# A change to a kernel

A Trainium2 kernel in raw Bass. Each change is traced through the code before it is run; then its result is given, and at the end why.

## The inputs

From the reference program:

~~~python
kernel_name = 'mk_adj_ffn_d4_adj_r2_3319c2'
~~~

The reference program's inputs, by name, type and shape:

~~~text
x: float32 [1354, 128]
adj: float32 [1354, 1354]
L0_gnn_W: float32 [128, 128]
L0_ffn_ln_w: float32 [128]
L0_ffn_ln_b: float32 [128]
L0_ffn_W: float32 [128, 128]
L0_ffn_b: float32 [128]
L1_gnn_W: float32 [128, 128]
L1_gnn_b: float32 [128]
L1_ffn_ln1_w: float32 [128]
L1_ffn_ln2_w: float32 [128]
L1_ffn_wq: float32 [128, 128]
L1_ffn_wk: float32 [64, 128]
L1_ffn_wv: float32 [64, 128]
L1_ffn_wo: float32 [128, 128]
L1_ffn_router_w: float32 [8, 128]
L1_ffn_w1: float32 [8, 341, 128]
L1_ffn_w2: float32 [8, 128, 341]
L1_ffn_w3: float32 [8, 341, 128]
L2_gnn_W: float32 [128]
L2_ffn_router_w1: float32 [128, 64]
L2_ffn_router_b1: float32 [64]
L2_ffn_router_w2: float32 [64, 6]
L2_ffn_router_b2: float32 [6]
L2_ffn_expert_w1: float32 [6, 128, 128]
L2_ffn_expert_b1: float32 [6, 128]
L2_ffn_expert_w2: float32 [6, 128, 128]
L2_ffn_expert_b2: float32 [6, 128]
L2_ffn_expert_w3: float32 [6, 128, 128]
L2_ffn_expert_b3: float32 [6, 128]
L3_gnn_W: float32 [128, 128]
L3_ffn_Wr: float32 [128, 8]
L3_ffn_br: float32 [8]
L3_ffn_W1: float32 [8, 128, 128]
L3_ffn_b1: float32 [8, 128]
L3_ffn_g1: float32 [8, 128]
L3_ffn_be1: float32 [8, 128]
L3_ffn_m1: float32 [8, 128]
L3_ffn_v1: float32 [8, 128]
L3_ffn_W2: float32 [8, 128, 128]
L3_ffn_b2: float32 [8, 128]
L3_ffn_g2: float32 [8, 128]
L3_ffn_be2: float32 [8, 128]
L3_ffn_m2: float32 [8, 128]
L3_ffn_v2: float32 [8, 128]
L3_ffn_Wo: float32 [8, 128, 128]
L3_ffn_bo: float32 [8, 128]
~~~

## The kernel

This version passes the check below. Parts that the changes do not touch are left out, as marked.

~~~python
from contextlib import ExitStack
import numpy as np
import concourse.bass as bass
from concourse import mybir
F32 = mybir.dt.float32
F32R = mybir.dt.float32r
ALU = mybir.AluOpType
ACT = mybir.ActivationFunctionType
AX = mybir.AxisListType
P = 128
T = 1354
NT = -(-T // P)
TP = NT * P
GROUPS = [range(4 * g, min(4 * g + 4, NT)) for g in range(-(-NT // 4))]
NG = len(GROUPS)
WIDTH = [P * len(g) for g in GROUPS]
COLS = [slice(512 * g, 512 * g + WIDTH[g]) for g in range(NG)]
FG = [range(3 * g, min(3 * g + 3, NT)) for g in range(-(-NT // 3))]
NF = len(FG)
FCOLS = [slice(P * g[0], P * (g[-1] + 1)) for g in FG]
EPS_LN = 1e-5
ITERS = 30
HID = 3 * P
# ... lines 24 to 28 left out
HEADS, KV_HEADS, HD = 4, 2, 32
# ... lines 30 to 50 left out
def expert_slots(eng, experts, lag, work, after=None):
# ... lines 52 to 57 left out
        if after and n in after:
# ... lines 59 to 67 left out
def build(nc, d, out, adj_lo_dram):
    ctx = ExitStack()
    with ctx:
        def sb(name, shape, dt=F32):
            return ctx.enter_context(nc.sbuf_tensor(name, shape, dt))
        def sem(name):
            return ctx.enter_context(nc.semaphore(name))
        adj_hi = sb("adj_hi", [P, NT, TP], F32R)
        adj_lo = sb("adj_lo", [P, NT, TP], F32R)
        x = sb("x", [P, TP])
        xn = sb("xn", [P, TP])
        split_hi = sb("split_hi", [P, TP], F32R)
        split_lo = sb("split_lo", [P, TP], F32R)
        R = [sb(f"work{i}", [P, TP]) for i in range(5)]
        ident = sb("ident", [P, P])
        ident_r = sb("ident_r", [P, P], F32R)
        ones = sb("ones", [P, P])
# ... lines 85 to 106 left out
        k_pad = sb("k_pad", [P, 1])
        mxc = sb("mxc", [P, NT * HEADS, NG])
# ... lines 109 to 113 left out
        second = sb("second", [P, NT, 8])
        score = sb("score", [P, NT, 8])
        wgt = sb("wgt", [P, NT, 8])
        descend = sb("descend", [P, 8])
        rt = sb("rt", [P, 6, NT])
        w_raw = R[0][:, 0:2 * HID]
        w_hi = [sb(f"w_hi{i}", [P, 2 * HID], F32R) for i in range(2)]
        w_lo = [sb(f"w_lo{i}", [P, 2 * HID], F32R) for i in range(2)]
# ... lines 122 to 127 stand in the diff
        par3 = sb("par3", [P, 4, 8])
        bn = sb("bn", [P, 10, 8])
        r2_w1 = sb("r2_w1", [P, P])
        r2_hi = sb("r2_hi", [P, P], F32R)
        r2_lo = sb("r2_lo", [P, P], F32R)
        r2_b1 = sb("r2_b1", [P, 1])
        r2_w2 = sb("r2_w2", [P, 8])
        r2_b2 = sb("r2_b2", [P, 8])
# ... lines 136 to 153 left out
        PS = [ctx.enter_context(nc.psum_tensor(f"bank{b}", [P, 512], F32)) for b in range(8)]
# ... lines 155 to 159 left out
        s_adj_out = sem("adj_lo_stored")
# ... lines 161 to 196 left out
        s_tt = sem("operand_transposed")
        s_thi = sem("operand_hi_ready")
        s_tlo = sem("operand_lo_ready")
        s_small2 = sem("small2_loaded")
# ... lines 201 to 208 left out
        s_vc = sem("v_copied")
        s_qr = sem("q_roped")
        s_qh = sem("q_hi_ready")
        s_ql = sem("q_lo_ready")
        s_kr = sem("k_roped")
        s_kh = sem("k_hi_ready")
        s_kl = sem("k_lo_ready")
        s_stack = sem("qk_stacked")
        s_mx = sem("scores_for_max")
        s_mxr = sem("scores_reduced")
        s_m = sem("max_ready")
        s_mt = sem("max_transposed")
        s_mrow = sem("max_rows_placed")
        s_sc = sem("scores_ready")
        s_e = sem("exp_ready")
# ... lines 224 to 229 stand in the diff
        s_lgp = sem("router_product")
        s_lg = sem("logits_shifted")
        s_ex = sem("router_exp")
        s_wgt = sem("expert_weights_ready")
        s_hid = sem("router_hidden_product")
        s_hidc = sem("router_hidden_ready")
        s_m2 = sem("top2_difference")
# ... lines 237 to 260 left out
        QS = [adj_lo[:, h, :] for h in range(HEADS)]
        KS = [adj_lo[:, HEADS + v, :] for v in range(KV_HEADS)]
        QH, QL, KHL = (adj_lo[:, HEADS + KV_HEADS + n, :] for n in range(3))
        VA = R[0][:].rearrange("p (t v c) -> p t v c", v=KV_HEADS, c=2 * HD)
# ... lines 265 to 267 left out
        MT = R[4][:, 0:512].rearrange("p (t h c) -> p t h c", h=HEADS, c=HD)
        HB = [[R[1 + j][:, 512 * b:512 * b + 512] for j in range(3)] for b in range(2)]
        SB = [R[4][:, 512 * b:512 * b + 512] for b in range(2)]
        SMALL2 = [(a_w, "a_w"), (a_ln1, "a_ln1"), (a_ln2, "a_ln2"), (a_wo, "a_wo"), (a_router, "a_router"), (mask_f, "mask"),
                  (k_pad, "k_pad"), (descend, "descend"), (par2, "par2"), (bn, "bn"), (r2_w1, "r2_w1"), (r2_b1, "r2_b1"),
                  (r2_w2, "r2_w2"), (r2_b2, "r2_b2"), (r3_w, "r3_w"), (r3_b, "r3_b"), (b3, "b3")]
        def max_pieces(g, h):
            for t in GROUPS[g]:
                for c in range(g + 1):
                    yield t, 512 * c, (512 if c < g else (t - 4 * g + 1) * P), c
# ... lines 278 to 283 stand in the diff
        for g in range(NG):
            for h in range(HEADS):
                ahead = list(max_pieces(g + 1, h)) if g + 1 < NG else []
                steps = list(key_steps(g))
                for n, step in enumerate(steps):
                    schedule.append(("key", g, h, step))
                    take = len(ahead) // (len(steps) - n)
                    schedule += [("max", g + 1, h, piece) for piece in ahead[:take]]
                    ahead = ahead[take:]
                schedule.append(("head", g, h, None))
            if g + 1 < NG:
                schedule.append(("rows", g + 1, 0, None))
        block = ctx.enter_context(nc.Block())
        @block.sync
        def _(sp):
            for t, src in ((ident, "ident"), (f0_wt, "f0_wt"), (f0_lnw, "f0_lnw"), (f0_lnb, "f0_lnb"), (f0_b, "f0_b")):
                sp.dma_start(t[:], d[src]).then_inc(s_small, 16)
            sp.dma_start(x[:].rearrange("p (t c) -> p t c", c=P),
                         d["x"].rearrange("(t p) c -> p t c", p=P)).then_inc(s_x, 16)
            for k in range(NT):
                if k >= 4:
                    sp.wait_ge(s_adj_lo, k - 3)
                sp.dma_start(R[k % 4][:], d["adj_t"][k * P:(k + 1) * P, :]).then_inc(s_adj[k % 4], 16)
            for t, src in ((gnn_w, "gnn_w"), (l1_bias, "l1_bias"), (l2_scale, "l2_scale")):
# ... lines 308 to 332 stand in the diff
            sp.wait_ge(s_adj_out, 16)
            sp.wait_ge(s_tt, 2 * NG)
            moe_up(0)
            sp.wait_ge(s_mlo, 1)
            moe_up(1)
            with sp.Fori(0, E1 // 2 - 1) as i:
                for s in range(2):
                    sp.wait_ge(s_mlo, i * 2 + (s + 2))
                    moe_up(i * 2 + (s + 2))
                    sp.wait_ge(s_my, i * 6 + 3 * (s + 1))
                    moe_down(i * 2 + (s + 2), s)
                    sp.dma_start(adj_lo[:, bass.ds(i * 2 + s, 1), :].bitcast(F32), adj_lo_dram[:, bass.ds(i * 2 + s, 1), :]).then_inc(s_reload, 16)
            sp.dma_start(adj_lo[:, E1 - 2:NT, :].bitcast(F32), adj_lo_dram[:, E1 - 2:NT, :]).then_inc(s_reload, 16)
            for n, experts, src in ((0, E2, "l2_w"), (1, E3, "l3_w")):
                sems = s_exp[n]
                loaded = (sems["even_loaded"], sems["odd_loaded"])
                def load(e, s):
                    sp.dma_start(w2[s].rearrange("p (a n) -> p a n", a=1), d[src][:, bass.ds(e, 1), :]).then_inc(loaded[s], 16)
                if n == 0:
                    sp.wait_ge(s_my, NG * E1)
                else:
                    sp.wait_ge(s_exp[0]["product3"], 3 * E2)
                load(0, 0)
                load(1, 1)
                with sp.Fori(0, experts // 2 - 1) as i:
                    for s in range(2):
                        sp.wait_ge(sems["product3"], i * 6 + 3 * (s + 1))
                        load(i * 2 + (s + 2), s)
        @block.tensor
        def _(pe):
            mm = nc.tensor.matmul
            pe.wait_ge(s_consts, 2)
            for k in range(NT):
                pe.wait_ge(s_adj_hi, k + 1)
                pe.wait_ge(s_adj_lo, k + 1)
                for g in range(NG):
                    mm(PS[g][:, 0:WIDTH[g]], ones_r[:], adj_hi[:, k, COLS[g]], start=(k == 0), stop=False)
                    last = mm(PS[g][:, 0:WIDTH[g]], ones_r[:], adj_lo[:, k, COLS[g]], start=False, stop=(k == NT - 1))
            last.then_inc(s_deg_row, 1)
            pe.wait_ge(s_f0_m, 2)
            mm(PS[7][:, 0:P], mean_w[:], f0_m[:], start=True, stop=True)
            mm(PS[7][:, P:2 * P], f0_lnb_b[:], f0_wt[:], start=True, stop=True).then_inc(s_f0_mm, 1)
            pe.wait_ge(s_deg_sb, 1)
            for t in range(NT):
                last = mm(PS[6][:, t:t + 1], R[4][0:1, t * P:(t + 1) * P], ones[0:1, 0:1], start=True, stop=True)
# ... lines 378 to 397 left out
            def tile_product(k, c, first, end):
                dst = PS[c][:, 0:WIDTH[c]]
                mm(dst, tile(split_hi, k), adj_hi[:, k, COLS[c]], start=first, stop=False)
                mm(dst, tile(split_hi, k), adj_lo[:, k, COLS[c]], start=False, stop=False)
                return mm(dst, tile(split_lo, k), adj_hi[:, k, COLS[c]], start=False, stop=end)
            def self_product(k, stop=False):
                dst = tile(PS[k // 4], k % 4)
                mm(dst, tile(split_hi, k), ident_r[:], start=False, stop=False)
                return mm(dst, tile(split_lo, k), ident_r[:], start=False, stop=stop)
            def mix(q, w):
                for g in range(NG):
                    pe.wait_ge(s_aggt, NG * q + g + 1)
                    for t in GROUPS[g]:
                        dst = tile(PS[3 + g], t % 4)
                        if w is None:
                            last = nc.tensor.transpose(dst, tile(R[1], t), ident[:])
                        else:
                            last = mm(dst, tile(R[1], t), gnn_w[:, w, :], start=True, stop=True)
# ... lines 416 to 420 left out
            def slot(place, count, valid):
                if valid(2):
                    g = place(2)
                    pe.wait_ge(s_h2, count(2))
                    for n, t in enumerate(FG[g]):
                        last = nc.tensor.transpose(tile(PS[g], n), tile(R[0], t), ident[:])
                    last.then_inc(s_tr, 1)
                if valid(1):
                    g = place(1)
                    pe.wait_ge(s_ht, count(1))
                    for n, t in enumerate(FG[g]):
                        last = mm(tile(PS[NF + g], n), tile(R[2], t), f0_m[:], start=True, stop=True)
# ... lines 433 to 436 left out
            def transpose_operand(n):
                for g in range(NG):
# ... lines 439 to 441 left out
                    last.then_inc(s_tt, 1)
            def three(dst, a_hi, a_lo, b_hi, b_lo, start=True, stop=True):
                mm(dst, a_hi, b_hi, start=start, stop=False)
                mm(dst, a_hi, b_lo, start=False, stop=False)
                return mm(dst, a_lo, b_hi, start=False, stop=stop)
            transpose_operand(0)
            pe.wait_ge(s_wlo, 1)
            for g in range(NG):
                pe.wait_ge(s_tlo, NG if g == 1 else g + 1)
                if g == 2:
                    pe.wait_ge(s_kr, 1)
                banks = (0, 1, 2) if g == 1 else (3, 4, 5)
                for n, b in enumerate(banks):
                    w = slice(P * n, P * (n + 1))
                    last = three(PS[b][:, 0:WIDTH[g]], a_whi[:, w], a_wlo[:, w], split_hi[:, COLS[g]], split_lo[:, COLS[g]])
                last.then_inc(s_q, 1)
                if g == 2:
                    pe.wait_ge(s_vc, 1)
                for t in GROUPS[g]:
# ... lines 461 to 470 stand in the diff
                pe.wait_ge(s_e, n + 1)
                mm(PS[5 + (g * HEADS + h) % 2][0:2 * HD, o:WIDTH[g]], VA[:, kt, h // 2, :], PT[n % 3][:, 0:WIDTH[g] - o],
                   start=first_key, stop=last_key).then_inc(s_pv, 1)
            for kind, g, h, item in schedule:
                if kind == "max":
# ... lines 476 to 481 stand in the diff
                        last = mm(dst[:, width - P:width], ident_r[:], mask[:, 0:P], start=False, stop=True)
                    last.then_inc(s_mx, 1)
                    n_max += 1
                elif kind == "rows":
                    pe.wait_ge(s_m, g + 1)
                    for t in GROUPS[g]:
                        last = nc.tensor.transpose(tile(PS[7], t % 4), R[4][:, (t % 4) * P:(t % 4 + 1) * P], ident[:])
                    last.then_inc(s_mt, 1)
                elif kind == "key":
# ... lines 491 to 496 stand in the diff
                    diagonal = kt >= 4 * g
                    last = mm(dst[:, 0:WIDTH[g] - o], KS[h // 2][:, kt * P:(kt + 1) * P], QS[h][:, 512 * g + o:512 * g + WIDTH[g]],
                              start=True, stop=not diagonal)
                    if diagonal:
                        last = mm(dst[:, 0:P], ident_r[:], mask[:, P:2 * P], start=False, stop=True)
                    last.then_inc(s_sc, 1)
                    if kt == 0 and n_head >= 2:
# ... lines 504 to 511 left out
            for g in range(NG):
                pe.wait_ge(s_y, g + 1)
                if g == 0:
                    pe.wait_ge(s_mxr, n_max)
                for t in GROUPS[g]:
                    last = mm(tile(PS[g], t % 4), tile(YT, t), a_wo[:], start=True, stop=True)
# ... lines 518 to 523 left out
            def moe(unit):
                up, down = unit(0), unit(-1)
                if up:
# ... lines 527 to 529 left out
                    for j in range(3):
                        wait_count(pe, s_mh, up.n * 3 + (j - 1))
                        for b in (0, 2):
                            w = slice(HID * (b // 2) + P * j, HID * (b // 2) + P * (j + 1))
                            last = three(PS[b + (up.parity + j) % 2][:, 0:WIDTH[g]], w_hi[s][:, w], w_lo[s][:, w], split_hi[:, COLS[g]], split_lo[:, COLS[g]])
                        last.then_inc(s_mp, 1)
                if down:
# ... lines 537 to 541 left out
                    for t in GROUPS[g]:
                        for j in range(3):
                            last = mm(tile(PS[4 + down.parity], t % 4), tile(HB[down.parity][j], t % 4), w2[s][:, j * P:(j + 1) * P],
# ... lines 545 to 551 left out
            def bias_slots(n, experts):
                def transposed(g):
# ... lines 554 to 556 left out
                    for t in GROUPS[g]:
                        last = mm(PS[7][0:experts, (t % 4) * P:(t % 4 + 1) * P], wgt[:, t, 0:experts], ident[:], start=True, stop=True)
                    last.then_inc(s_wt, 1)
                def product(g):
# ... lines 561 to 563 left out
                    for t in GROUPS[g]:
                        last = mm(tile(PS[6], t % 4), R[3][0:experts, t * P:(t + 1) * P], b3[0:experts, n, :], start=True, stop=True)
# ... lines 566 to 572 left out
            def expert_layer(n, experts):
                sems = s_exp[n]
                def work(unit):
                    one, two, three_ = unit(0), unit(-1), unit(-2)
                    if one:
                        if one.group == 0:
                            pe.wait_ge(sems["w1_lo"], one.expert + 1)
                        three(PS[one.parity][:, 0:WIDTH[one.group]], w_hi[one.slot][:, 0:P], w_lo[one.slot][:, 0:P],
                              split_hi[:, COLS[one.group]], split_lo[:, COLS[one.group]]).then_inc(sems["product1"], 1)
                    if two:
                        pe.wait_ge(sems["hidden1"], two.n + 1)
                        mm(PS[2 + two.parity][:, 0:WIDTH[two.group]], w2[two.slot][:, P:2 * P], HB[two.parity][0][:, 0:WIDTH[two.group]],
                           start=True, stop=True).then_inc(sems["product2"], 1)
                    if three_:
                        pe.wait_ge(sems["hidden2"], three_.n + 1)
                        wait_count(pe, sems["accumulated"], three_.n - 1)
                        for t in GROUPS[three_.group]:
                            last = mm(tile(PS[4 + three_.parity], t % 4), tile(HB[three_.parity][1], t % 4), w2[three_.slot][:, 2 * P:3 * P],
# ... lines 591 to 597 left out
            for g in range(NG):
                three(PS[3 + g][:, 0:WIDTH[g]], r2_hi[:], r2_lo[:], split_hi[:, COLS[g]], split_lo[:, COLS[g]]).then_inc(s_hid, 1)
            for t in range(NT):
                if t % 4 == 0:
                    pe.wait_ge(s_hidc, t // 4 + 1)
                last = mm(PS[6][:, t * 8:t * 8 + E2], R[1][0:64, t * P:(t + 1) * P], r2_w2[0:64, 0:E2], start=True, stop=True)
# ... lines 604 to 615 left out
        def _(act):
# ... lines 617 to 621 left out
            for k in range(NT):
                act.wait_ge(s_adj[k % 4], 16 * (k // 4 + 1))
                nc.scalar.activation(adj_hi[:, k, :], R[k % 4][:], ACT.Copy).then_inc(s_adj_hi, 1)
            act.wait_ge(s_deg_row, 1)
            for g in range(NG):
                ins = nc.scalar.activation(R[4][0:1, COLS[g]], PS[g][0:1, 0:WIDTH[g]], ACT.Copy)
            ins.then_inc(s_deg_sb, 1)
            def hi_part(n):
                for g in range(NG):
                    act.wait_ge(s_feat, NG * n + g + 1)
                    nc.scalar.activation(split_hi[:, COLS[g]], R[0][:, COLS[g]], ACT.Copy).then_inc(s_hi, 1)
            def copy_aggregate(q):
                for g in range(NG):
                    act.wait_ge(s_agg, NG * q + g + 1)
                    if q == 2:
                        ins = nc.scalar.activation(R[1][:, COLS[g]], PS[g][:, 0:WIDTH[g]], ACT.Identity, scale=l2_scale[:, 0:1])
                    else:
                        ins = nc.scalar.activation(R[1][:, COLS[g]], PS[g][:, 0:WIDTH[g]], ACT.Copy)
                    ins.then_inc(s_aggt, 1)
            hi_part(0)
            copy_aggregate(0)
            for g in range(NG):
                act.wait_ge(s_relu, g + 1)
# ... lines 645 to 650 stand in the diff
                    c = FCOLS[place(3)]
                    act.wait_ge(s_h1, count(3))
                    nc.scalar.activation(R[1][:, c], R[0][:, c], ACT.Sigmoid, scale=1 / GAIN).then_inc(s_sg, 1)
                if valid(4):
                    c = FCOLS[place(4)]
                    act.wait_ge(s_h, count(4))
                    nc.scalar.activation(R[1][:, c], R[0][:, c], ACT.Tanh, scale=1 / GAIN).then_inc(s_t, 1)
                if valid(2):
                    g = place(2)
# ... lines 660 to 665 stand in the diff
                act.wait_ge(s_pre, g + 1)
                nc.scalar.activation(R[2][:, COLS[g]], R[2][:, COLS[g]], ACT.Tanh).then_inc(s_tanh1, 1)
            def squares(n):
                for g in range(NG):
                    if n == 0:
                        act.wait_ge(s_xn, g + 1)
                    else:
                        act.wait_ge(s_x2, g + 1)
# ... lines 674 to 676 left out
            def operand_hi(n):
                for g in range(NG):
                    act.wait_ge(s_tt, NG * n + g + 1)
                    nc.scalar.activation(split_hi[:, COLS[g]], PS[g][:, 0:WIDTH[g]], ACT.Copy).then_inc(s_thi, 1)
            act.wait_ge(s_small2, 16 * len(SMALL2))
            nc.scalar.activation(a_whi[:], a_w[:], ACT.Copy, scale=a_ln1[:, 0:1])
            nc.scalar.activation(a_rhi[:], a_router[:], ACT.Copy, scale=a_ln2[:, 0:1])
            nc.scalar.activation(r2_hi[:], r2_w1[:], ACT.Copy)
# ... lines 685 to 690 stand in the diff
                act.wait_ge(s_kr, g + 1)
                nc.scalar.activation(KHL[0:64, COLS[g]], R[2][0:64, COLS[g]], ACT.Copy).then_inc(s_kh, 1)
                act.wait_ge(s_v, g + 1)
# ... lines 694 to 699 stand in the diff
                act.wait_ge(s_pv, keys_before(g, h) + len(list(key_steps(g))))
                if h == 0 and g > 0:
                    act.wait_ge(s_y, g)
                bank = PS[5 + (g * HEADS + h) % 2]
                nc.scalar.activation(YT[HD * h:HD * (h + 1), COLS[g]], bank[0:HD, 0:WIDTH[g]], ACT.Copy)
                nc.scalar.activation(RL[HD * h:HD * (h + 1), 0:WIDTH[g]], bank[HD:2 * HD, 0:WIDTH[g]], ACT.Copy).then_inc(s_yl, 1)
            for kind, g, h, item in schedule:
                if kind == "head":
# ... lines 708 to 715 stand in the diff
                elif kind == "key":
                    kt, o = item
                    act.wait_ge(s_sc, n_key + 1)
                    if n_key >= 3:
                        act.wait_ge(s_pv, n_key - 2)
                    nc.scalar.activation(PT[n_key % 3][:, 0:WIDTH[g] - o], PS[3 + n_key % 2][:, 0:WIDTH[g] - o], ACT.Exp,
                                         scale=float(HD) ** -0.5).then_inc(s_e, 1)
                    n_key += 1
# ... lines 724 to 732 left out
            def split_moe(s, count):
                act.wait_ge(s_raw, count)
                nc.scalar.activation(w_hi[s][:], w_raw, ACT.Copy, scale=a_ln2[:, 0:1]).then_inc(s_mhi, 1)
            def moe(unit):
# ... lines 737 to 739 left out
                w = WIDTH[up.group]
# ... lines 741 to 752 left out
            def expert_layer(n, experts, after):
                sems = s_exp[n]
                def hidden(layer, u):
                    act.wait_ge(sems[f"product{layer}"], u.n + 1)
                    w = WIDTH[u.group]
# ... lines 758 to 769 left out
            def split_expert(n, s, count):
                sems = s_exp[n]
                act.wait_ge(sems["odd_loaded" if s else "even_loaded"], count)
                nc.scalar.activation(w_hi[s][:, 0:P], w2[s][:, 0:P], ACT.Copy).then_inc(sems["w1_hi"], 1)
            def transposed_weights(n, experts):
                def copy(g):
                    act.wait_ge(s_wt, NG * n + g + 1)
                    nc.scalar.activation(R[3][0:experts, COLS[g]], PS[7][0:experts, 0:WIDTH[g]], ACT.Copy).then_inc(s_wtc, 1)
# ... lines 778 to 780 left out
            for g in range(NG):
                act.wait_ge(s_hid, g + 1)
                nc.scalar.activation(R[1][:, COLS[g]], PS[3 + g][:, 0:WIDTH[g]], ACT.Relu, bias=r2_b1[:, 0:1]).then_inc(s_hidc, 1)
# ... lines 784 to 795 left out
        def _(pool):
# ... lines 797 to 803 left out
            nc.gpsimd.memset(ones[:], 1.0)
            link(nc.gpsimd.memset(mean_w[:], 1 / P))
            nc.gpsimd.memset(f0_lnb_b[:], 1.0).then_inc(s_consts, 1)
            def rstd(n, scale=None):
                for g in range(NG):
                    c = slice(GROUPS[g][0], GROUPS[g][-1] + 1)
# ... lines 810 to 819 left out
                    if isinstance(scale, float):
                        ins = nc.gpsimd.tensor_scalar(rss[:, c], rs[:, c], scale, None, ALU.mult)
                    else:
                        ins = nc.gpsimd.tensor_tensor(rss[:, c], rs[:, c], scale[:, c], ALU.mult)
# ... lines 824 to 826 left out
            for g in range(NG):
                c = slice(GROUPS[g][0], GROUPS[g][-1] + 1)
# ... lines 829 to 832 left out
            def slot(place, count, valid):
                if valid(1):
                    g = place(1)
                    c = slice(FG[g][0], FG[g][-1] + 1)
# ... lines 837 to 843 left out
                    nc.gpsimd.tensor_tensor(R[0][:, c], R[0][:, c], R[1][:, c], ALU.add).then_inc(s_h1, 1)
            recurrent_slots(pool, slot)
            rstd(2)
            def rms(n):
                for g in range(NG):
                    c = slice(GROUPS[g][0], GROUPS[g][-1] + 1)
                    pool.wait_ge(s_sq3, NG * n + g + 1)
                    link(nc.gpsimd.tensor_scalar(ssq[:, c], ssq[:, c], 1 / P, EPS_RMS, ALU.mult, ALU.add))
# ... lines 852 to 857 stand in the diff
                nc.gpsimd.tensor_tensor(bn[:, v, :], bn[:, v, :], power[:, 0:8], ALU.pow).then_inc(s_bnr, 1)
            rms(1)
            rstd(4)
            rstd(5)
            rstd(6, sinv)
            rstd(7)
        @block.vector
        def _(dve):
# ... lines 866 to 873 left out
            def norm_stats(src):
                for g in range(NG):
                    for t in GROUPS[g]:
                        ins = nc.vector.bn_stats(stats[:, t, :], tile(src, t))
# ... lines 878 to 881 left out
            def normalise(dst, n, ready, groups=GROUPS):
                for group in groups:
                    dve.wait_ge(s_rstd, NG * n + group[-1] // 4 + 1)
                    for t in group:
                        ins = nc.vector.tensor_scalar(tile(dst, t), tile(x, t), mv[:, t, 0:1], rss[:, t:t + 1], ALU.subtract, ALU.mult)
                    ins.then_inc(ready, 1)
            def lo_part(n):
                for g in range(NG):
                    dve.wait_ge(s_hi, NG * n + g + 1)
                    nc.vector.tensor_tensor(split_lo[:, COLS[g]], R[0][:, COLS[g]], split_hi[:, COLS[g]].bitcast(F32), ALU.subtract).then_inc(s_lo, 1)
            def operand_lo(n):
                for g in range(NG):
                    dve.wait_ge(s_thi, NG * n + g + 1)
                    nc.vector.tensor_tensor(split_lo[:, COLS[g]], PS[g][:, 0:WIDTH[g]], split_hi[:, COLS[g]].bitcast(F32), ALU.subtract).then_inc(s_tlo, 1)
            def times_rms(n):
                for g in range(NG):
                    dve.wait_ge(s_rms, NG * n + g + 1)
                    for t in GROUPS[g]:
                        ins = nc.vector.tensor_scalar(tile(R[0], t), tile(xn, t), rnorm[:, t:t + 1], None, ALU.mult)
                    ins.then_inc(s_tin, 1)
            def over(small, experts):
                return small.unsqueeze(2).to_broadcast([P, NT, experts])
            def softmax_begin(n, experts, bias):
                dve.wait_ge(s_lgp, n + 1)
                src = PS[6][:, 0:NT * 8].rearrange("p (t e) -> p t e", e=8)[:, :, 0:experts]
                l = lg[:, :, 0:experts]
                if bias is None:
                    link(nc.vector.tensor_copy(l, src))
                else:
                    link(nc.vector.tensor_tensor(l, src, bias[:, 0:experts].unsqueeze(1).to_broadcast([P, NT, experts]), ALU.add))
                link(nc.vector.tensor_reduce(rt[:, 0, :], l, AX.X, ALU.max))
                nc.vector.tensor_tensor(l, l, over(rt[:, 0, :], experts), ALU.subtract).then_inc(s_lg, 1)
            def softmax_end(n, experts):
# ... lines 915 to 918 left out
                link(nc.vector.tensor_tensor(p, p, over(rt[:, 1, :], experts), ALU.mult))
            def best(onehot, src, experts, value):
                sc = score[:, :, 0:experts]
                link(nc.vector.tensor_reduce(rt[:, value, :], src, AX.X, ALU.max))
                link(nc.vector.tensor_tensor(sc, src, over(rt[:, value, :], experts), ALU.is_equal))
                link(nc.vector.tensor_tensor(sc, sc, descend[:, 0:experts].unsqueeze(1).to_broadcast([P, NT, experts]), ALU.mult))
                link(nc.vector.tensor_reduce(rt[:, 0, :], sc, AX.X, ALU.max))
                link(nc.vector.tensor_tensor(onehot, sc, over(rt[:, 0, :], experts), ALU.is_equal))
            def top2(experts):
                f, s2, l, p = (b[:, :, 0:experts] for b in (first, second, lg, probs))
                best(f, p, experts, 2)
                link(nc.vector.scalar_tensor_tensor(l, f, -2.0, p, ALU.mult, ALU.add))
                best(s2, l, experts, 3)
            def accumulate(dst_bank, s, g):
                for t in GROUPS[g]:
                    ins = nc.vector.scalar_tensor_tensor(tile(x, t), tile(dst_bank, t % 4), wcol[s][:, t:t + 1], tile(x, t), ALU.mult, ALU.add)
                return ins
            def later_layers():
                dve.wait_ge(s_small2, 16 * len(SMALL2))
                dve.wait_ge(s_whi, 1)
                nc.vector.scalar_tensor_tensor(a_wlo[:], a_w[:], a_ln1[:, 0:1], a_whi[:].bitcast(F32), ALU.mult, ALU.subtract).then_inc(s_wlo, 1)
                nc.vector.scalar_tensor_tensor(a_rlo[:], a_router[:], a_ln2[:, 0:1], a_rhi[:].bitcast(F32), ALU.mult, ALU.subtract)
# ... lines 941 to 948 left out
                dve.wait_ge(s_adj_out, 16)
                for g in range(NG):
                    bq, br, bk = (0, 1, 2) if g == 1 else (3, 4, 5)
                    w, c = WIDTH[g], COLS[g]
                    dve.wait_ge(s_q, g + 1)
                    nc.vector.tensor_tensor(R[1][:, c], PS[bq][:, 0:w], R[3][:, c], ALU.mult)
                    link(nc.vector.tensor_tensor(R[2][:, c], PS[br][:, 0:w], R[4][:, c], ALU.mult))
                    nc.vector.tensor_tensor(R[1][:, c], R[1][:, c], R[2][:, c], ALU.add).then_inc(s_qr, 1)
                    nc.vector.tensor_tensor(k_scratch[:, 0:w], PS[bk][0:64, 0:w], R[3][0:64, c], ALU.mult)
                    dve.wait_ge(s_qr, g + 1)
                    link(nc.vector.tensor_tensor(R[2][0:64, c], PS[bk][64:128, 0:w], R[4][64:128, c], ALU.mult))
                    nc.vector.tensor_tensor(R[2][0:64, c], R[2][0:64, c], k_scratch[:, 0:w], ALU.add).then_inc(s_kr, 1)
                    dve.wait_ge(s_qh, g + 1)
# ... lines 962 to 971 stand in the diff
                finished = None
                def divide(g):
                    dve.wait_ge(s_yl, HEADS * (g + 1))
                    link(nc.vector.reciprocal(RL[:, 0:WIDTH[g]], RL[:, 0:WIDTH[g]]))
                    nc.vector.tensor_tensor(YT[:, COLS[g]], YT[:, COLS[g]], RL[:, 0:WIDTH[g]], ALU.mult).then_inc(s_y, 1)
                for kind, g, h, item in schedule:
                    if kind == "max":
                        t, k0, width, c = item
                        dve.wait_ge(s_mx, n_max + 1)
                        nc.vector.tensor_reduce(mxc[:, t * HEADS + h, c:c + 1], PS[n_max % 3][:, 0:width], AX.X, ALU.max).then_inc(s_mxr, 1)
                        n_max += 1
                    elif kind == "rows":
                        n = len(GROUPS[g]) * HEADS
                        dve.wait_ge(s_mxr, n_max)
                        link(nc.vector.tensor_reduce(m_neg[:, 0:n], mxc[:, 4 * g * HEADS:4 * g * HEADS + n, 0:g + 1], AX.X, ALU.max))
                        link(nc.vector.tensor_scalar(m_hi[:, 0:n], m_neg[:, 0:n], -1.0, None, ALU.mult))
# ... lines 988 to 990 left out
                        hi3 = m_hi[:, 0:n].bitcast(F32).rearrange("p (t h) -> p t h", h=HEADS)
                        nc.vector.tensor_copy(MT[:, 0:nt, :, 0], hi3)
                        nc.vector.scalar_tensor_tensor(MT[:, 0:nt, :, 1], m_neg[:, 0:n].rearrange("p (t h) -> p t h", h=HEADS), -1.0, hi3,
                                                       ALU.mult, ALU.subtract).then_inc(s_m, 1)
                    elif kind == "key":
                        continue
                    elif h == HEADS - 1:
# ... lines 998 to 1002 left out
                for g in range(NG):
                    dve.wait_ge(s_wo, g + 1)
                    nc.vector.tensor_tensor(xn[:, COLS[g]], xn[:, COLS[g]], PS[g][:, 0:WIDTH[g]], ALU.add).then_inc(s_x2, 1)
# ... lines 1006 to 1009 left out
                def split_moe(s, count):
                    dve.wait_ge(s_mhi, count)
                    nc.vector.scalar_tensor_tensor(w_lo[s][:], w_raw, a_ln2[:, 0:1], w_hi[s][:].bitcast(F32), ALU.mult, ALU.subtract).then_inc(s_mlo, 1)
                def moe(unit):
                    up, down, ahead = unit(0), unit(-1), unit(NG)
                    if up:
                        w = WIDTH[up.group]
                        for j in range(3):
# ... lines 1018 to 1020 left out
                            nc.vector.tensor_tensor(HB[up.parity][j][:, 0:w], SB[b][:, 0:w], PS[2 + b][:, 0:w], ALU.mult).then_inc(s_mh, 1)
# ... lines 1022 to 1030 left out
                def route():
# ... lines 1032 to 1036 left out
                    link(nc.vector.tensor_tensor(wgt[:], first[:], over(rt[:, 2, :], E1), ALU.mult))
                    link(nc.vector.tensor_tensor(second[:], second[:], over(rt[:, 3, :], E1), ALU.mult))
                    link(nc.vector.tensor_tensor(wgt[:], wgt[:], second[:], ALU.add))
                    link(nc.vector.tensor_tensor(wgt[:], wgt[:], over(rt[:, 5, :], E1), ALU.mult))
# ... lines 1041 to 1047 left out
                for g in range(NG):
                    dve.wait_ge(s_mix, 2 * NG + g + 1)
                    ins = nc.vector.tensor_tensor(x[:, COLS[g]], x[:, COLS[g]], PS[3 + g][:, 0:WIDTH[g]], ALU.add)
                ins.then_inc(s_xup, 1)
                dve.wait_ge(s_xup, 1)
                def add_bias_term(n):
                    def add(g):
                        dve.wait_ge(s_exp[n]["accumulated"], g + 2)
                        dve.wait_ge(s_b3, NG * n + g + 1)
                        nc.vector.tensor_tensor(x[:, COLS[g]], x[:, COLS[g]], PS[6][:, 0:WIDTH[g]], ALU.add).then_inc(s_badd, 1)
                        dve.wait_ge(s_badd, NG * n + g + 1)
                    return {3 + g: (lambda g=g: add(g)) for g in range(NG)}
                def split_expert(n, par, e, s):
# ... lines 1061 to 1063 left out
                    nc.vector.tensor_tensor(w_lo[s][:, 0:P], w2[s][:, 0:P], w_hi[s][:, 0:P].bitcast(F32), ALU.subtract).then_inc(sems["w1_lo"], 1)
# ... lines 1065 to 1089 left out
                def weigh_two():
# ... lines 1091 to 1093 left out
                    link(nc.vector.tensor_tensor(rt[:, 5, :], rt[:, 5, :], rt[:, 1, :], ALU.mult))
                    w = wgt[:, :, 0:E2]
                    link(nc.vector.tensor_tensor(w, first[:, :, 0:E2], over(rt[:, 1, :], E2), ALU.mult))
                    link(nc.vector.tensor_tensor(second[:, :, 0:E2], second[:, :, 0:E2], over(rt[:, 5, :], E2), ALU.mult))
# ... lines 1098 to 1103 left out
                for g in range(NG):
                    dve.wait_ge(s_mix, 3 * NG + g + 1)
                    for t in GROUPS[g]:
                        ins = nc.vector.scalar_tensor_tensor(tile(x, t), tile(PS[3 + g], t % 4), sinv[:, t:t + 1], tile(x, t), ALU.mult, ALU.add)
# ... lines 1108 to 1110 left out
                for k in range(2):
                    link(nc.vector.tensor_tensor(par3[:, 2 * k, :], bn[:, 5 * k, :], bn[:, 5 * k + 3, :], ALU.mult))
                    link(nc.vector.tensor_tensor(par3[:, 2 * k + 1, :], bn[:, 5 * k + 4, :], bn[:, 5 * k + 2, :], ALU.subtract))
                    link(nc.vector.tensor_tensor(par3[:, 2 * k + 1, :], par3[:, 2 * k + 1, :], par3[:, 2 * k, :], ALU.mult))
# ... lines 1115 to 1126 left out
            nc.vector.tensor_copy(ones_r[:], ones[:]).then_inc(s_consts, 1)
            dve.wait_ge(s_small, 5 * 16)
            link(nc.vector.tensor_copy(ident_r[:], ident[:]))
            nc.vector.tensor_scalar(f0_m[:], f0_wt[:], f0_lnw[:, 0:1], None, ALU.mult).then_inc(s_f0_m, 1)
            nc.vector.tensor_scalar(f0_lnb_b[:], f0_lnb_b[:], f0_lnb[:, 0:1], None, ALU.mult).then_inc(s_f0_m, 1)
# ... lines 1132 to 1138 left out
            nc.vector.tensor_scalar(f0_m[:], f0_m[:], GAIN, None, ALU.mult)
            nc.vector.tensor_scalar(f0_b[:], f0_b[:], GAIN, None, ALU.mult).then_inc(s_f0_w, 1)
# ... lines 1141 to 1148 left out
            for g in range(NG):
                dve.wait_ge(s_mix, g + 1)
                for t in GROUPS[g]:
                    ins = nc.vector.tensor_scalar(tile(R[2], t), tile(PS[3 + g], t % 4), dinv[:, t:t + 1], 0.0, ALU.mult, ALU.max)
                ins.then_inc(s_relu, 1)
            for g in range(NG):
                dve.wait_ge(s_rnorm, g + 1)
                for t in GROUPS[g]:
                    ins = nc.vector.scalar_tensor_tensor(tile(x, t), tile(R[2], t), rnorm[:, t:t + 1], tile(x, t), ALU.mult, ALU.add)
# ... lines 1158 to 1160 left out
            def slot(place, count, valid):
                if valid(0):
# ... lines 1163 to 1165 left out
                    for m, t in enumerate(FG[g]):
                        ins = nc.vector.scalar_tensor_tensor(tile(R[0], t), tile(PS[NF + g], m), rss[:, t:t + 1], f0_b[:], ALU.mult, ALU.add)
# ... lines 1168 to 1175 left out
                if valid(3):
                    c = FCOLS[place(3)]
                    dve.wait_ge(s_sg, count(3))
                    nc.vector.tensor_tensor(R[0][:, c], R[0][:, c], R[1][:, c], ALU.mult).then_inc(s_h2, 1)
# ... lines 1180 to 1185 left out
            link(nc.vector.scalar_tensor_tensor(x[:], R[0][:], 1 / GAIN, x[:], ALU.mult, ALU.add))
# ... lines 1187 to 1189 left out
            for g in range(NG):
                dve.wait_ge(s_mix, NG + g + 1)
                for t in GROUPS[g]:
                    ins = nc.vector.scalar_tensor_tensor(tile(R[2], t), tile(PS[3 + g], t % 4), rdeg[:, t:t + 1], l1_bias[:], ALU.mult, ALU.add)
                ins.then_inc(s_pre, 1)
            for g in range(NG):
                dve.wait_ge(s_tanh1, g + 1)
                ins = nc.vector.tensor_tensor(x[:, COLS[g]], x[:, COLS[g]], R[2][:, COLS[g]], ALU.add)
# ... lines 1198 to 1201 left out
        def _(sp):
            sp.wait_ge(s_final, 1)
            full = NT - 1
            sp.dma_start(out[0:full * P, :].rearrange("(t p) c -> p t c", p=P),
                         x[:, 0:full * P].rearrange("p (t c) -> p t c", c=P)).then_inc(s_out, 16)
            sp.dma_start(out[full * P:T, :], x[0:T - full * P, full * P:]).then_inc(s_out, 16)
            sp.wait_ge(s_out, 32)
def kernel(**inputs):
    import concourse.bacc as bacc
    from concourse.bass_utils import run_bass_kernel_spmd
    a = {k: np.asarray(v) for k, v in inputs.items()}
    f32 = np.float32
    def rep(v):
        return np.broadcast_to(v, (P,) + v.shape)
    adj_t = np.eye(TP, dtype=f32)
    adj_t[:T, :T] = a["adj"].T
    x_pad = np.zeros((TP, P), f32)
    x_pad[:T] = a["x"]
    arrays = {
        "x": x_pad,
        "adj_t": adj_t,
        "ident": np.eye(P, dtype=f32),
# ... lines 1224 to 1227 left out
        "gnn_w": np.stack([a["L0_gnn_W"], a["L1_gnn_W"], a["L3_gnn_W"].T], axis=1),
# ... lines 1229 to 1231 left out
    inv_freq = 1.0 / 10000.0 ** (np.arange(0, HD, 2, dtype=f32) / HD)
    freqs = np.outer(np.arange(TP, dtype=f32), inv_freq).astype(f32)
    emb = np.concatenate([freqs, freqs], axis=-1)
    sign = np.where(np.arange(HD) < HD // 2, -1, 1).astype(f32)[:, None]
    arrays["cos"] = np.tile(np.cos(emb).T, (P // HD, 1)).astype(f32)
    arrays["sin"] = np.tile(np.sin(emb).T * sign, (P // HD, 1)).astype(f32)
    def rotated(w):
        return w.reshape(-1, 2, HD // 2, P)[:, ::-1].reshape(w.shape)
    wq, wk, wv = a["L1_ffn_wq"], a["L1_ffn_wk"], a["L1_ffn_wv"]
    arrays["a_w"] = np.concatenate([wq, rotated(wq), wk, rotated(wk), wv]).T
    arrays["a_ln1"] = a["L1_ffn_ln1_w"][:, None]
    arrays["a_ln2"] = a["L1_ffn_ln2_w"][:, None]
    arrays["a_wo"] = a["L1_ffn_wo"].T
    arrays["a_router"] = a["L1_ffn_router_w"].T
    later = np.triu(np.ones((P, P), bool), 1)
    arrays["mask"] = np.concatenate([np.where(later, MASKED, 0), np.where(later.T, MASKED, 0)], axis=1).astype(f32)
# ... lines 1248 to 1253 stand in the diff
    w13[:, :, 0, :hid] = a["L1_ffn_w1"].transpose(2, 0, 1)
    w13[:, :, 1, :hid] = a["L1_ffn_w3"].transpose(2, 0, 1)
    arrays["moe_w13"] = w13.reshape(P, E1, 2 * HID)
    down = np.zeros((E1, HID, P), f32)
    down[:, :hid] = a["L1_ffn_w2"].transpose(0, 2, 1)
    arrays["moe_w2"] = down.reshape(E1, 3, P, P).transpose(2, 0, 1, 3).reshape(P, E1, HID)
    def layers3(w1, w2, w3):
        return np.concatenate([w.transpose(1, 0, 2) for w in (w1, w2, w3)], axis=2)
    def columns(v, n=8):
        full = np.zeros((P, n), f32)
        full[:, :v.shape[0]] = v.T
        return full
    arrays["l2_w"] = layers3(a["L2_ffn_expert_w1"], a["L2_ffn_expert_w2"], a["L2_ffn_expert_w3"])
    arrays["l3_w"] = layers3(a["L3_ffn_W1"], a["L3_ffn_W2"], a["L3_ffn_Wo"])
    one = np.ones((P, 8), f32)
    arrays["par2"] = np.stack([one, columns(a["L2_ffn_expert_b1"]), one, columns(a["L2_ffn_expert_b2"])], axis=1)
    arrays["bn"] = np.stack([columns(a["L3_ffn_" + k + n]) for n in "12" for k in ("g", "be", "m", "v", "b")], axis=1)
    rw1 = np.zeros((P, P), f32)
    rw1[:, :64] = a["L2_ffn_router_w1"]
    arrays["r2_w1"] = rw1
    rb1 = np.zeros((P, 1), f32)
    rb1[:64, 0] = a["L2_ffn_router_b1"]
    arrays["r2_b1"] = rb1
    rw2 = np.zeros((P, 8), f32)
    rw2[:64, :E2] = a["L2_ffn_router_w2"]
    arrays["r2_w2"] = rw2
    rb2 = np.zeros(8, f32)
    rb2[:E2] = a["L2_ffn_router_b2"]
    arrays["r2_b2"] = rep(rb2)
    arrays["r3_w"] = a["L3_ffn_Wr"]
    arrays["r3_b"] = rep(a["L3_ffn_br"])
    last_bias = np.zeros((8, 2, P), f32)
    last_bias[:E2, 0] = a["L2_ffn_expert_b3"]
    last_bias[:E3, 1] = a["L3_ffn_bo"]
    arrays["b3"] = last_bias
    nc = bacc.Bacc("TRN2", target_bir_lowering=False, num_devices=1)
    sent, d = {}, {}
    for name, v in arrays.items():
        sent[f"in_{name}"] = np.ascontiguousarray(v)
        d[name] = nc.dram_tensor(f"in_{name}", v.shape, F32, kind="ExternalInput").ap()
    out = nc.dram_tensor("out_x", (T, P), F32, kind="ExternalOutput").ap()
    adj_lo_dram = nc.dram_tensor("adj_lo_store", (P, NT, TP), F32).ap()
# ... lines 1296 to 1298 left out
~~~

## The check

Each version is built for the chip and then run in the instruction-level simulator with its race detector on. The run must end, and the outputs must be finite and agree with the reference within bounds. A version can fail by a data race, a semaphore race, a deadlock, NaN or inf, wrong values, a read of memory that it has not written, or a refusal by the build. The simulator fills memory that was never written with NaN and refuses most reads of bytes that still belong to an earlier tile.

## Change 1, to the kernel above

~~~diff
--- before.py
+++ after.py
@@ -122,6 +122,7 @@
         w2_both = sb("w2_both", [P, 2 * HID])
         w2 = [w2_both[:, HID * i:HID * (i + 1)] for i in range(2)]
         k_scratch = w2_both[0:64, :]
+        select_q, select_k = w_hi[0][:], w_lo[0][:, 0:2 * 96]
         wcol = [sb(f"wcol{i}", [P, NT]) for i in range(2)]
         pcol = [sb(f"pcol{i}", [P, 4]) for i in range(2)]
         par2 = sb("par2", [P, 4, 8])
@@ -224,6 +225,10 @@
         s_pv = sem("pv_done")
         s_y = sem("head_output_ready")
         s_badd = sem("bias_terms_added")
+        s_select = sem("selections_loaded")
+        s_selected = sem("selections_rounded")
+        s_pads = sem("pads_ready")
+        s_st3 = sem("stack_product_ready")
         s_yl = sem("head_sums_copied")
         s_wo = sem("attention_projected")
         s_x2 = sem("attention_residual")
@@ -278,6 +283,8 @@
         def key_steps(g):
             for kt in range(GROUPS[g][-1] + 1):
                 yield kt, max(0, kt - 4 * g) * P
+        def stack_bank(g, n):
+            return ((0, 1, 2, 7) if g < 2 else (3, 4, 5, 7))[(6 * (g % 2) + n) % 4]
         def keys_before(g, h):
             return sum(HEADS * len(list(key_steps(b))) for b in range(g)) + h * len(list(key_steps(g)))
         schedule = [("max", 0, h, piece) for h in range(HEADS) for piece in max_pieces(0, h)] + [("rows", 0, 0, None)]
@@ -308,25 +315,19 @@
                 sp.dma_start(t[:], d[src]).then_inc(s_small, 16)
             for t, src in SMALL2:
                 sp.dma_start(t[:], d[src]).then_inc(s_small2, 16)
+            sp.dma_start(w2_both[:], d["select_q"]).then_inc(s_select, 16)
+            sp.wait_ge(s_selected, 1)
+            sp.dma_start(w2_both[:, 0:2 * 96], d["select_k"]).then_inc(s_select, 16)
             sp.wait_ge(s_adj_lo, NT)
             sp.dma_start(adj_lo_dram, adj_lo[:].bitcast(F32)).then_inc(s_adj_out, 16)
             sp.wait_ge(s_ssq, NG)
             sp.dma_start(R[3][:], d["cos"]).then_inc(s_trig, 16)
             sp.dma_start(R[4][:], d["sin"]).then_inc(s_trig, 16)
-            sp.wait_ge(s_ql, NG)
-            sp.wait_ge(s_kl, NG)
-            for h in range(HEADS):
-                rows = slice(HD * h, HD * (h + 1))
-                for part, src in enumerate((QH, QH, QL)):
-                    sp.dma_start(QS[h][HD * part:HD * (part + 1), :].bitcast(F32), src[rows, :].bitcast(F32)).then_inc(s_stack, 16)
-            for v in range(KV_HEADS):
-                for part, first_row in enumerate((0, 64, 0)):
-                    rows = slice(first_row + HD * v, first_row + HD * (v + 1))
-                    sp.dma_start(KS[v][HD * part:HD * (part + 1), :].bitcast(F32), KHL[rows, :].bitcast(F32)).then_inc(s_stack, 16)
             def moe_up(e):
                 sp.dma_start(w_raw.rearrange("p (a n) -> p a n", a=1), d["moe_w13"][:, bass.ds(e, 1), :]).then_inc(s_raw, 16)
             def moe_down(e, s):
                 sp.dma_start(w2[s].rearrange("p (a n) -> p a n", a=1), d["moe_w2"][:, bass.ds(e, 1), :]).then_inc(s_w2[s], 16)
+            sp.wait_ge(s_kl, NG)
             moe_down(0, 0)
             moe_down(1, 1)
             sp.wait_ge(s_y, NG)
@@ -461,10 +462,28 @@
                     last = three(PS[6 + g % 2][:, (t % 4) * 64:(t % 4 + 1) * 64], tile(split_hi, t), tile(split_lo, t),
                                  a_whi[:, 384:448], a_wlo[:, 384:448])
                 last.then_inc(s_v, 1)
-            pe.wait_ge(s_stack, 18 * 16)
-            pe.wait_ge(s_kr, NG)
-            pe.wait_ge(s_vc, NG)
+            pe.wait_ge(s_selected, 2)
+            pe.wait_ge(s_kr, 2)
+            pe.wait_ge(s_vc, 2)
+            for g in range(NG):
+                pe.wait_ge(s_kr, g + 1)
+                pe.wait_ge(s_ql, g + 1)
+                for n in range(HEADS + KV_HEADS):
+                    if n == HEADS:
+                        pe.wait_ge(s_kl, g + 1)
+                    before = (HEADS + KV_HEADS) * g + n - (4 if g < 2 or n >= 4 else 6)
+                    if before >= 0:
+                        pe.wait_ge(s_stack, before + 1)
+                    dst = PS[stack_bank(g, n)][0:96, 0:WIDTH[g]]
+                    if n < HEADS:
+                        mm(dst, select_q[:, 96 * n:96 * (n + 1)], QH[:, COLS[g]], start=True, stop=False)
+                        last = mm(dst, select_q[:, 96 * (HEADS + n):96 * (HEADS + n + 1)], QL[:, COLS[g]], start=False, stop=True)
+                    else:
+                        last = mm(dst, select_k[:, 96 * (n - HEADS):96 * (n - HEADS + 1)], KHL[:, COLS[g]], start=True, stop=True)
+                    last.then_inc(s_st3, 1)
+            pe.wait_ge(s_stack, 2 * (HEADS + KV_HEADS))
             n_max = n_key = n_head = 0
+            max_0 = HEADS * len(list(max_pieces(0, 0)))
             pending = []
             def values(n, g, h, step, first_key, last_key):
                 kt, o = step
@@ -476,6 +495,8 @@
                     t, k0, width, c = item
                     if n_max >= 3:
                         pe.wait_ge(s_mxr, n_max - 2)
+                    if n_max == max_0:
+                        pe.wait_ge(s_stack, NG * (HEADS + KV_HEADS))
                     dst = PS[n_max % 3]
                     last = mm(dst[:, 0:width], QS[h][0:96, t * P:(t + 1) * P], KS[h // 2][0:96, k0:k0 + width], start=True, stop=c < g)
                     if c == g:
@@ -491,6 +512,9 @@
                     kt, o = item
                     if kt == 0 and h == 0:
                         pe.wait_ge(s_mrow, g + 1)
+                        pe.wait_ge(s_stack, NG * (HEADS + KV_HEADS))
+                        pe.wait_ge(s_vc, NG)
+                        pe.wait_ge(s_pads, 1 + KV_HEADS)
                     if n_key >= 2:
                         pe.wait_ge(s_e, n_key - 1)
                     dst = PS[3 + n_key % 2]
@@ -645,6 +669,8 @@
                 for t in GROUPS[g]:
                     ins = nc.scalar.activation(tile(R[3], t), tile(R[2], t), ACT.Square, accum_out=ssq[:, t:t + 1])
                 ins.then_inc(s_ssq, 1)
+            act.wait_ge(s_select, 16)
+            nc.scalar.activation(select_q, w2_both[:], ACT.Copy).then_inc(s_selected, 1)
             nc.scalar.preload_act_table(ACT.Sigmoid)
             def slot(place, count, valid):
                 if valid(3):
@@ -660,6 +686,8 @@
                     act.wait_ge(s_tr, count(2))
                     nc.scalar.activation(R[2][:, FCOLS[g]], PS[g][:, 0:P * len(FG[g])], ACT.Copy).then_inc(s_ht, 1)
             recurrent_slots(act, slot)
+            act.wait_ge(s_select, 32)
+            nc.scalar.activation(select_k, w2_both[:, 0:2 * 96], ACT.Copy).then_inc(s_selected, 1)
             hi_part(1)
             copy_aggregate(1)
             for g in range(NG):
@@ -685,6 +713,11 @@
             nc.scalar.activation(r3_hi[:], r3_w[:], ACT.Copy).then_inc(s_whi, 1)
             squares(0)
             operand_hi(0)
+            def copy_stacks(g):
+                w = WIDTH[g]
+                for n, dst in enumerate(QS + KS):
+                    act.wait_ge(s_st3, (HEADS + KV_HEADS) * g + n + 1)
+                    nc.scalar.activation(dst[0:96, COLS[g]], PS[stack_bank(g, n)][0:96, 0:w], ACT.Copy).then_inc(s_stack, 1)
             for g in range(NG):
                 act.wait_ge(s_qr, g + 1)
                 nc.scalar.activation(QH[:, COLS[g]], R[1][:, COLS[g]], ACT.Copy).then_inc(s_qh, 1)
@@ -694,6 +727,10 @@
                 n = len(GROUPS[g])
                 nc.scalar.activation(VA[:, 4 * g:4 * g + n, :, 0:HD],
                                      PS[6 + g % 2][:, 0:64 * n].rearrange("p (t v c) -> p t v c", v=KV_HEADS, c=HD), ACT.Copy).then_inc(s_vc, 1)
+                if g > 1:
+                    copy_stacks(g - 2)
+            copy_stacks(NG - 2)
+            copy_stacks(NG - 1)
             n_key = 0
             finished = None
             def copy_head(g, h):
@@ -708,8 +745,6 @@
                     finished = (g, h)
                 elif kind == "rows":
                     act.wait_ge(s_mt, g + 1)
-                    if g == 0:
-                        act.wait_ge(s_stack, 18 * 16)
                     for hh in range(HEADS):
                         ins = nc.scalar.activation(QS[hh][96:128, COLS[g]], PS[7][HD * hh:HD * (hh + 1), 0:WIDTH[g]], ACT.Copy)
                     ins.then_inc(s_mrow, 1)
@@ -852,6 +887,15 @@
                     nc.gpsimd.tensor_tensor(rnorm[:, c], ssq[:, c], power[:, c], ALU.pow).then_inc(s_rms, 1)
             rstd(3)
             rms(0)
+            pool.wait_ge(s_tt, NG)
+            nc.gpsimd.memset(VA[:, :, :, HD:2 * HD], 1.0).then_inc(s_pads, 1)
+            pool.wait_ge(s_pads, 1)
+            pool.wait_ge(s_small2, 16 * len(SMALL2))
+            pool.wait_ge(s_adj_out, 16)
+            for v in range(KV_HEADS):
+                nc.gpsimd.tensor_scalar(KS[v][96:128, :], ones[96:128, 0:1].to_broadcast([32, TP]), k_pad[96:128, 0:1], None,
+                                        ALU.mult).then_inc(s_pads, 1)
+                pool.wait_ge(s_pads, v + 2)
             pool.wait_ge(s_small2, 16 * len(SMALL2))
             for v in (3, 8):
                 link(nc.gpsimd.tensor_scalar(bn[:, v, :], bn[:, v, :], EPS_BN, None, ALU.add))
@@ -962,10 +1006,6 @@
                     nc.vector.tensor_tensor(QL[:, c], R[1][:, c], QH[:, c].bitcast(F32), ALU.subtract).then_inc(s_ql, 1)
                     dve.wait_ge(s_kh, g + 1)
                     nc.vector.tensor_tensor(KHL[64:128, c], R[2][0:64, c], KHL[0:64, c].bitcast(F32), ALU.subtract).then_inc(s_kl, 1)
-                for v in range(KV_HEADS):
-                    nc.vector.tensor_scalar(KS[v][96:128, :], ones[96:128, 0:1].to_broadcast([32, TP]), k_pad[96:128, 0:1], None, ALU.mult)
-                dve.wait_ge(s_tt, NG)
-                nc.vector.memset(VA[:, :, :, HD:2 * HD], 1.0)
                 dve.wait_ge(s_kl, NG)
                 link(nc.vector.memset(R[4][:, 0:512], 0.0))
                 n_max = 0
@@ -1248,6 +1288,18 @@
     pad_rows = np.zeros((P, 1), f32)
     pad_rows[96:98] = 1
     arrays["k_pad"] = pad_rows
+    select_q = np.zeros((P, 2 * HEADS, 96), f32)
+    select_k = np.zeros((P, KV_HEADS, 96), f32)
+    lane = np.arange(HD)
+    for h in range(HEADS):
+        select_q[HD * h + lane, h, lane] = 1
+        select_q[HD * h + lane, h, HD + lane] = 1
+        select_q[HD * h + lane, HEADS + h, 2 * HD + lane] = 1
+    for v in range(KV_HEADS):
+        for part, first_row in enumerate((0, 64, 0)):
+            select_k[first_row + HD * v + lane, v, HD * part + lane] = 1
+    arrays["select_q"] = select_q.reshape(P, -1)
+    arrays["select_k"] = select_k.reshape(P, -1)
     arrays["descend"] = rep(np.arange(8, 0, -1).astype(f32))
     hid = a["L1_ffn_w1"].shape[1]
     w13 = np.zeros((P, E1, 2, HID), f32)
~~~

### Trace

1. The hunks in order, with T = 1354, NT = 11, TP = 1408, NG = 3, WIDTH = 512, 512, 384.
 - `select_q` aliases w_hi[0] ([128, 768]) and `select_k` aliases w_lo[0][:, 0:192].
 - Four semaphores are added: s_select, s_selected, s_pads, s_st3.
 - `stack_bank(g, n)` maps stacking products to banks 0, 1, 2, 7 (g < 2) or 3, 4, 5, 7 (g = 2).
 - Sync: two selection loads go into w2_both; the 18 stacking DMAs and their s_ql wait go; s_kl now guards `moe_down`.
 - PE: 18 selection products are added, then a wait on s_stack 12. Waits on s_stack 18 move to the first group-1 max, and those on s_stack, s_vc and s_pads to the first key of each group.
 - ACT: two selection roundings and `copy_stacks` are added; the s_stack wait at rows 0 goes.
 - Pool: VA and KS pads are written. DVE: the same pads are removed.
 - Host: select_q [128, 8, 96] and select_k [128, 2, 96] are built.

2. Are the shapes legal? 8 × 96 = 768 equals w2_both and w_hi[0]; 2 × 96 = 192 fits w_lo[0]. A product writes [96, 512] fp32, which is 2 KiB, one bank. ACT copies PSUM partitions 0:96 to QS/KS rows 0:96 as F32R, and the selections are rounded by ACT into F32R. There is no new SBUF allocation.

3. Is w2_both loaded and reused safely? Load one counts s_select to 16, and ACT waits 16, copies, and raises s_selected to 1. Sync waits for 1 before load two, so the two loads never share the count in flight. ACT waits 32 and copies `select_k`. DVE's first k_scratch write follows `dve.wait_ge(s_whi, 1)`, which ACT raises after that copy. `moe_down` follows s_kl 3, after the last k_scratch read. This lifetime is ordered.

4. Do the aliases survive until the last product? PE waits s_selected 2 first. ACT's `split_moe` writes w_hi[0] only after s_raw, from `moe_up(0)` behind s_y 3, long after ACT has waited s_st3 18. w_lo[0] is written by DVE behind s_mhi. Both hold.

5. Could Pool's pads strike live data? `pool.wait_ge(s_tt, NG)` comes after PE's transposes of R[0], and `pool.wait_ge(s_adj_out, 16)` covers the store of adj_lo; PE's adj_lo reads precede those transposes in program order. VA's pad columns 32:64 are disjoint from ACT's 0:32. GpSimd touches only SBUF here. s_pads runs 1, 2, 3, and PE's key wait is `1 + KV_HEADS` = 3. The self waits match 1, 2, 3.

6. Do the products and copies wait for each other in a cycle? ACT reaches `copy_stacks(0)` in iteration g = 2, after QH, KHL and VA of group 2. Those need s_qr 3, s_kr 3 and s_v 3, which come from PE projections issued before the selection loop. PE's entry waits, s_kr 2 and s_vc 2, are raised by then or earlier. Product 4 needs s_stack 1, the first copy. There is no cycle.

7. What occupied the banks before? Projection g = 1 used banks 0, 1, 2, and `pe.wait_ge(s_kr, 2)` covers DVE's reads of them. V products for g = 1 used PS[7], covered by s_vc 2. Projection g = 2 used 3, 4, 5, covered by s_kr 3 at g = 2. PS[6] is not used by the selection products.

8. The bank table by hand, with index i = 6g + n:
 - g = 0: i 0..5 → 0, 1, 2, 7, 0, 1.
 - g = 1: offset 6, so (6 + n) % 4 gives i 6..11 → 2, 7, 0, 1, 2, 7.
 - g = 2: offset 0, so i 12..17 → 3, 4, 5, 7, 3, 4.
 ACT copies in the same order, so copy i raises s_stack to i + 1.

9. Does `before` name the prior user each time? For g < 2 it is i − 4: i = 4 waits for copy 0 (bank 0), i = 7 for copy 3 (bank 7), i = 11 for copy 7 (bank 7). These match. At g = 2, i = 12, 13, 14 subtract 6 and wait for copies 6, 7, 8; banks 3, 4, 5 are already free. i = 16 waits for copy 12 (bank 3) and i = 17 for copy 13 (bank 4), both right.

10. The remaining one is g = 2, n = 3, i = 15, bank 7. `before` = 15 − 6 = 9, so PE waits s_stack ≥ 10, meaning copy 9 (bank 1) is done. The previous user of bank 7 is i = 11, whose copy raises s_stack to 12. Can another wait close the gap? At g = 2 PE waits s_kr 3 and s_ql 3. s_ql 3 rests on s_qh 3, which ACT raises in loop iteration 2, before even `copy_stacks(0)`. The s_kl wait stands at n = 4, after this product. Nothing orders copy 11 before product 15.

11. Traced in time: ACT finishes copy 9 and starts copy 10 (bank 2). PE is released at 10 and its first matmul with `start=True` writes PS[7][0:96, 0:384]. ACT has yet to read PS[7] for KS[1], group 1. The write and read touch the same bank and partitions. The Trainium skill's PSUM page states that the chip does not arbitrate such a pair and reports a collision. Here product 11's data would also be overwritten before its copy.

12. Are there later uses of bank 7? The loop ends with `pe.wait_ge(s_stack, 12)`. The group-0 maxima use banks 0 to 2, whose last copy is s_stack 11, so those are safe. Rows 0 then transposes into PS[7] behind `pe.wait_ge(s_m, 1)`, which comes from DVE after the 16 maxima. Copy 15 of bank 7 raises s_stack to 16, while PE has only seen 12; the wait for 18 at `n_max == max_0` comes after rows 0. In the printed lines DVE has no wait on ACT's stack copies, so this is a second unordered pair, less tight in time. Lines 988 to 990 are left out, but step 10 does not depend on them.

13. Are the key banks 3 and 4 safe? The first key waits s_stack 18, s_vc 3 and s_pads 3, so its reads of KS, QS and VA are covered. QS rows 96:128, written at rows 0, are disjoint from the copied rows 0:96.

14. Weighing: allocation, operand legality, semaphore counts and liveness all hold. Step 10 is met first and is missing its order on every schedule: PE overwrites bank 7 at s_stack 10 while ACT's read of product 11 completes only at 12. Rows 0 on the same bank comes later. Stale or wrong KS values would follow, but the race detector should report the unordered PSUM accesses first. The forecast is a data race on PS[7].

Verdict before the run: it fails with a data race (chance of passing: 4 in 100).

### Result

The version failed with a data race.

~~~text
PsumBankConflict: PSUM bank conflict (core 0): PE WRITE(bank7) and the earlier Activation READ(bank7) both use PSUM bank 7, partitions 0-31, and nothing orders them: the earlier instruction is Activation instruction #441 and engine PE is only synchronized with Activation instructions through #439.
Prior Instruction I-3310 : ACT Activation wait:S[stack_product_ready]>=12 out=[dt.float32r@adj_lo_set+7552:[[15488, 96], [1, 512]]] in=[dt.float32@bank7_set:[[512, 96], [1, 512]], 0, 1, 0] func=ActivationFunctionType.Copy  update:S[qk_stacked]++1
Current Instruction I-839 :  PE Matmult wait:S[qk_stacked]>=10 out=[dt.float32@bank7_set:[[512, 96], [1, 384]]] in=[dt.float32r@adj_lo_set+9472:[[15488, 128], [1, 384]], dt.float32r@w_hi0_set+288:[[768, 128], [1, 96]]] start_tensor_calc=True stop_tensor_calc=False tile_size=(128, 128) tile_position=(0, 0) 
~~~

## Trying a fix

Trace steps 10 and 11 found this fault: PE's product 15 waits only for qk_stacked 10, while Activation's bank7 read belongs to stack_product_ready 12. The `before` line must select copy 11 at n = 3. Step 12's missing order before rows 0 is the same slip and needs a wait too.

~~~diff
--- before.py
+++ after.py
@@ -472,5 +472,5 @@
                     if n == HEADS:
                         pe.wait_ge(s_kl, g + 1)
-                    before = (HEADS + KV_HEADS) * g + n - (4 if g < 2 or n >= 4 else 6)
+                    before = (HEADS + KV_HEADS) * g + n - (4 if g < 2 or n >= 3 else 6)
                     if before >= 0:
                         pe.wait_ge(s_stack, before + 1)
@@ -506,4 +506,5 @@
                 elif kind == "rows":
                     pe.wait_ge(s_m, g + 1)
+                    pe.wait_ge(s_stack, NG * (HEADS + KV_HEADS))
                     for t in GROUPS[g]:
                         last = nc.tensor.transpose(tile(PS[7], t % 4), R[4][:, (t % 4) * P:(t % 4 + 1) * P], ident[:])
~~~

Product 15 now waits for `s_stack` 12, so copy 11 has read bank 7 before its overwrite. Rows 0 waits for 18, which covers copy 15. All 18 products precede that wait and ACT makes its copies before its own rows branch, so neither wait closes a cycle. No storage is added. The remaining risk is an unordered pair resting on left-out lines, such as the aliases of PT and YT, which the first report hid. Chance of passing: 88 in 100.

The patched version passed the check.

The run confirms that the checked program now passes, though it was not run on a chip. Both hunks went in together, so the `rows` wait is not proven alone. The patch cures the fault. Rows 0 needs 16 for bank 7 and waits for 18, which gives up overlap with copies 16 and 17. The later waits for 18, in the max and key branches, add no order.

## Why change 1 failed

Another engine may rewrite a bank, in the 32-partition quadrants that its last reader reads, only when that reader has completed, so here some wait must cover that reader's copy; a later count, or an order through another engine, serves as well. Before the change, PE made no stacking products, and its waits for all stacking DMAs, `s_kr` 3 and `s_vc` 3 stood before the first maxima. The rule rests on the Trainium skill's PSUM page, which adds that colliding reads return wrong data. A chip can be harmed whenever PE gets ahead, even without same-cycle overlap; not run.

The trace in hindsight. The forecast was right, and step 10 decided it.

Step 12 has one false count: "PE has only seen 12". Products 16 and 17 wait for `before + 1` = 13 and 14, so PE has seen 14 by then. The step's finding stands, because the bank 7 copy of product 15 raises `s_stack` to 16. That second pair, `rows` 0 transposing into PS[7], was not reached by the failing run. The patched version orders it by waiting for `NG * (HEADS + KV_HEADS)` = 18 before the transposes. That finding leans partly on the left-out DVE lines, as the step says.

To carry over. When PSUM banks rotate through a table that changes between groups, list bank and last reader for every product, and compare each wait with that reader's count, especially for a bank that both table rows share.
